# A change to a kernel

A Trainium2 kernel in raw Bass. Each change is traced through the code before it is run; then its result is given, and at the end why.

## The inputs

From the reference program:

~~~python
kernel_name = 'mk_decoder_preln_d1_seqx_r4_f8b758'
~~~

The reference program's inputs, by name, type and shape:

~~~text
x: float32 [16, 128, 256]
ctx_512: float32 [16, 128, 128]
L0_attn_w_qkv: float32 [3072, 256]
L0_attn_w_proj: float32 [256, 1024]
L0_attn_b_proj: float32 [256]
L0_xattn_Wq: float32 [256, 1024]
L0_xattn_Wk: float32 [128, 1024]
L0_xattn_Wv: float32 [128, 1024]
L0_xattn_Wo: float32 [1024, 256]
L0_xattn_bo: float32 [256]
L0_ffn_wi_w: float32 [1024, 256]
L0_ffn_wo_w: float32 [256, 1024]
L0_ffn_lora_As: float32 [8, 16, 256]
L0_ffn_lora_Bs: float32 [8, 1024, 16]
L0_ffn_top_k_indices: int32 [2]
L0_ffn_top_k_values: float32 [2]
~~~

## The kernel

This version passes the check below. Parts that the changes do not touch are left out, as marked.

~~~python
import numpy as np
import concourse.bass as bass
from concourse import mybir
from concourse.alu_op_type import AluOpType as ALU
F32 = mybir.dt.float32
F32R = mybir.dt.float32r
BF16 = mybir.dt.bfloat16
I16 = mybir.dt.int16
I32 = mybir.dt.int32
ACT = mybir.ActivationFunctionType
AX = mybir.AxisListType.X
P = 128
B, NT, D = 16, 128, 256
H, DH = 16, 64
E = H * DH
F = 1024
CTX = 128
RANK = 16
GB = 4
G = B // GB
TOK = GB * NT
KD = D // P
NP = H // 2
NF = F // P
FIX = 4096.0
GROW = 1.0 + 2.0 ** -22
LOW = -(8.0 * FIX - 1.0)
EPS = 1e-5
def sbuf_map(nc):
    state = {"at": (nc.sbuf_base + 63) // 64 * 64}
    def place(name, shape, dtype, at=None):
        nbytes = int(np.prod(shape[1:])) * mybir.dt.size(dtype)
        nbytes = (nbytes + 31) // 32 * 32
        if at is None:
            at = state["at"]
            state["at"] = at + nbytes
        return nc.alloc_sbuf_tensor_at(name, list(shape), dtype, offset=at), at, at + nbytes
    return place, state
def block_index(s):
    return 4 * s if s < 4 else 16 + 2 * (s - 4)
BLOCKS = block_index(8)
def build(nc, x, ctx, w_qkv, w_proj, b_proj, Wq, Wk, Wv, Wo, bo, wi_w, wo_w, lora_As, lora_Bs,
          top_i, top_v, out):
    place, mem = sbuf_map(nc)
    def sb(name, shape, dtype, at=None):
        return place(name, shape, dtype, at)[0]
    x_sb = sb("x_sb", [P, B, D], F32)
    region_a = mem["at"]
    wqkvT_hi = sb("wqkvT_hi", [P, KD, 3 * E], F32R)
    wqkvT_lo = sb("wqkvT_lo", [P, KD, 3 * E], F32R)
    wpT_hi = sb("wpT_hi", [P, NP, D], F32R)
    wpT_lo = sb("wpT_lo", [P, NP, D], F32R)
    region_b = mem["at"]
    wq_hi = sb("wq_hi", [P, KD, E], F32R)
    wq_lo = sb("wq_lo", [P, KD, E], F32R)
    wk_hi = sb("wk_hi", [P, E], F32R)
    wk_lo = sb("wk_lo", [P, E], F32R)
    wv_hi = sb("wv_hi", [P, E], F32R)
    wv_lo = sb("wv_lo", [P, E], F32R)
    wo_hi = sb("wo_hi", [P, NP, D], F32R)
    wo_lo = sb("wo_lo", [P, NP, D], F32R)
    wqkv_raw, _, nxt = place("wqkv_raw", [P, 3 * NP, D], F32, at=region_b)
    wp_raw, _, nxt = place("wp_raw", [P, KD, E], F32, at=nxt)
    raw_b = sb("raw_b", [P, E], F32)
    xn = sb("xn", [P, GB, D], F32)
    xnT_hi = sb("xnT_hi", [P, KD, TOK], F32R)
    xnT_lo = sb("xnT_lo", [P, KD, TOK], F32R)
    v_sb = sb("v_sb", [P, GB, E], F32)
    q_sb = sb("q_sb", [P, 2, TOK], F32)
    k_sb = sb("k_sb", [P, 2, TOK], F32)
    e_sb = sb("e_sb", [P, 2, 8, NT], F32)
    p_int = sb("p_int", [P, 8, NT], I16)
    s_sgn = sb("s_sgn", [P, 2, TOK], BF16)
    o_sgn = sb("o_sgn", [P, TOK], BF16)
    aT_sb = sb("aT_sb", [P, 8, NT], F32)
    oT_hi = sb("oT_hi", [P, TOK], F32R)
    oT_lo = sb("oT_lo", [P, TOK], F32R)
    sgn = sb("sgn", [P, 2, TOK], BF16)
    ri = sb("ri", [P, 2, TOK], I16)
    near0 = sb("near0", [P, 2, TOK], F32)
    si = sb("si", [P, 2, TOK], I16)
    oi = sb("oi", [P, TOK], I16)
    zi = sb("zi", [P, TOK], I16)
    ident = sb("ident", [P, P], F32)
    ident_b = sb("ident_b", [P, P], BF16)
    bias_a = sb("bias_a", [P, D], F32)
    bn_st = sb("bn_st", [P, GB, 6], F32)
    mv = sb("mv", [P, GB, 2], F32)
    veps = sb("veps", [P, GB], F32)
    rstd = sb("rstd", [P, GB], F32)
    mhalf = sb("mhalf", [P, GB], F32)
    sums = sb("sums", [P, 8], F32)
    rsum = sb("rsum", [P, 2, 8], F32)
    rsc = sb("rsc", [P, 8], F32)
    mx = sb("mx", [P, 8], F32)
    neg_max = sb("neg_max", [P, 8], F32)
    bias_b = sb("bias_b", [P, D], F32)
    growth = sb("growth", [P, 8], F32)
    top_sb = sb("top_sb", [P, 2], F32)
    ctx_sb, _, nxt = place("ctx_sb", [P, GB, CTX], F32, at=region_a)
    cT_hi, _, nxt = place("cT_hi", [P, TOK], F32R, at=nxt)
    cT_lo, _, nxt = place("cT_lo", [P, TOK], F32R, at=nxt)
    p_f, _, nxt = place("p_f", [P, 8, NT], F32, at=nxt)
    wi_raw, _, nxt = place("wi_raw", [P, NF, D], F32, at=nxt)
    wd_raw, _, nxt = place("wd_raw", [P, KD, F], F32, at=nxt)
    lb_raw, _, nxt = place("lb_raw", [P, NF, 2, RANK], F32, at=nxt)
    lb1, _, nxt = place("lb1", [P, NF, 3, 2, RANK], F32, at=nxt)
    lb2, _, nxt = place("lb2", [P, NF, 3, 2, RANK], F32, at=nxt)
    la_raw, _, nxt = place("la_raw", [2 * RANK, D], F32, at=nxt)
    idx_sb, _, nxt = place("idx_sb", [1, 2], I32, at=nxt)
    hid0, _, nxt = place("hid0", [P, 2, TOK], F32, at=nxt)
    relu1, _, nxt = place("relu1", [P, TOK], F32, at=nxt)
    hid, _, nxt = place("hid", [P, TOK], F32, at=nxt)
    lowT, _, nxt = place("lowT", [96, TOK], F32R, at=nxt)
    assert nxt <= region_a + 4 * KD * 3 * E * 2
    lb1T, _, nxt = place("lb1T", [96, F], F32R, at=nxt)
    lb2T, _, nxt = place("lb2T", [96, F], F32R, at=nxt)
    laT_hi, _, nxt = place("laT_hi", [P, KD, P], F32R, at=nxt)
    laT_lo, _, nxt = place("laT_lo", [P, KD, P], F32R, at=nxt)
    oT2_hi, _, nxt = place("oT2_hi", [P, TOK], F32R, at=nxt)
    oT2_lo, _, nxt = place("oT2_lo", [P, TOK], F32R, at=nxt)
    assert nxt <= region_b
    tile_hi, tile_lo = (oT_hi, oT2_hi), (oT_lo, oT2_lo)
    wiT_hi, _, nxt = place("wiT_hi", [P, KD, F], F32R, at=region_b)
    wiT_lo, _, nxt = place("wiT_lo", [P, KD, F], F32R, at=nxt)
    wdT_hi, _, nxt = place("wdT_hi", [P, NF, D], F32R, at=nxt)
    wdT_lo, _, nxt = place("wdT_lo", [P, NF, D], F32R, at=nxt)
    assert nxt <= region_b + 4 * 8 * E
    assert mem["at"] <= nc.sbuf_usable_end, mem["at"] - nc.sbuf_usable_end
    banks = [nc.alloc_psum_tensor(f"bank{i}", [P, 512], F32) for i in range(8)]
    y_ps = banks[0:2]
    proj_ps = banks[2:4]
    s_ps = banks[4:6]
    t_ps = banks[6]
    o_ps = banks[7]
    one_ps = banks[2]
    pT_ps = (banks[3], banks[6])
    low_ps = banks[2]
    up_ps = banks[4:8]
    def sem(name):
        return nc.alloc_semaphore(name)
    ld_x0, ld_xr, ld_wq, ld_wk, ld_wv, ld_wp, ld_b = (
        sem(n) for n in ("ld_x0", "ld_xr", "ld_wq", "ld_wk", "ld_wv", "ld_wp", "ld_b"))
    ld_wq2, out_done = sem("ld_wq2"), sem("out_done")
    ld_raw, ld_bhi, ld_bb = sem("ld_raw"), sem("ld_bhi"), sem("ld_bb")
    ld_ctx, ld_cw, ld_idx, ld_top = sem("ld_ctx"), sem("ld_cw"), sem("ld_idx"), sem("ld_top")
    wb_lo, g_tick = sem("wb_lo"), sem("g_tick")
    b_cT, b_chi, b_clo, b_blk, b_q, b_k, b_v = (
        sem(n) for n in ("b_cT", "b_chi", "b_clo", "b_blk", "b_q", "b_k", "b_v"))
    b_S, b_mx, b_nm, b_e, b_rs, b_p, b_T = (sem(n) for n in ("b_S", "b_mx", "b_nm", "b_e", "b_rs", "b_p", "b_T"))
    b_pT, b_av, b_ohi, b_olo, b_pj = (sem(n) for n in ("b_pT", "b_av", "b_ohi", "b_olo", "b_pj"))
    b_z, b_x = sem("b_z"), sem("b_x")
    g_lb, cw_T, cw_hi, cw_lo = sem("g_lb"), sem("cw_T"), sem("cw_hi"), sem("cw_lo")
    c_t, c_thi, c_tlo, c_u, c_u2 = (sem(n) for n in ("c_t", "c_thi", "c_tlo", "c_u", "c_u2"))
    c_g0, c_r1, c_g, c_ghi, c_glo, c_dn, c_x = (sem(n) for n in ("c_g0", "c_r1", "c_g", "c_ghi", "c_glo", "c_dn", "c_x"))
    g_const, g_rstd = sem("g_const"), sem("g_rstd")
    w_T, w_hi, w_lo = sem("w_T"), sem("w_hi"), sem("w_lo")
    idb = sem("idb")
    ln_bn, ln_mv, ln_xn, ln_T, ln_hi, ln_lo = (sem(n) for n in ("ln_bn", "ln_mv", "ln_xn", "ln_T", "ln_hi", "ln_lo"))
    g_veps = sem("g_veps")
    a_blk, a_sgn, a_ri, a_fx = sem("a_blk"), sem("a_sgn"), sem("a_ri"), sem("a_fx")
    a_S, a_ssgn, a_si, a_clip, a_e = (sem(n) for n in ("a_S", "a_ssgn", "a_si", "a_clip", "a_e"))
    a_rs, a_rsc, a_p, a_T, a_aT = (sem(n) for n in ("a_rs", "a_rsc", "a_p", "a_T", "a_aT"))
    a_av, a_osgn, a_oi, a_ohi, a_olo, a_pj = (sem(n) for n in ("a_av", "a_osgn", "a_oi", "a_ohi", "a_olo", "a_pj"))
    a_z, a_zn, a_zi, a_zf, a_x = (sem(n) for n in ("a_z", "a_zn", "a_zi", "a_zf", "a_x"))
    def wait(eng, s, value):
        if isinstance(value, int) and value <= 0:
            return
        eng.wait_ge(s, value)
    PREP = []
    for sec in range(3):
        for half in range(2):
            for kt in range(KD):
                PREP.append(("qkv", sec * 8 + half * 4, kt))
    for et in range(0, NP, 2):
        PREP.append(("proj", et, None))
    PREP_BANKS = [banks[i] for i in (0, 1, 2, 3, 4, 5, 6, 7, 0, 1, 6, 7, 0, 1, 0, 1)]
    PREP_PARTS = [range(0, 8), range(8, 10), range(10, 14), range(14, len(PREP))]
    B_CHUNKS = [(Wq.rearrange("(t p) e -> p t e", p=P)[:, i, :], wq_hi[:, i, :], wq_lo[:, i, :]) for i in range(KD)]
    B_CHUNKS += [(Wk, wk_hi[:, :], wk_lo[:, :]), (Wv, wv_hi[:, :], wv_lo[:, :])]
    B_CHUNKS += [(Wo.rearrange("(t p) d -> p t d", p=P)[:, 4 * i:4 * i + 4, :], wo_hi[:, 4 * i:4 * i + 4, :],
                  wo_lo[:, 4 * i:4 * i + 4, :]) for i in range(2)]
    C_PREP = [("la", 0, None)] + [("up", t, kt) for t in (0, 4) for kt in range(KD)]
    C_PREP += [("lb1", t, None) for t in (0, 4)] + [("lb2", t, None) for t in (0, 4)]
    C_PREP += [("down", t, None) for t in range(0, NF, 2)]
    C_BANKS = [banks[i] for i in (2, 4, 5, 2, 4, 5, 4, 5, 4, 6, 7, 3, 6)]
    C_PARTS = [range(0, 6), range(6, 9), range(9, len(C_PREP))]
    with nc.Block() as block:
        @block.sync
        def _(sp):
            rows = w_qkv.rearrange("(t p) d -> p t d", p=P)
            sp.dma_start(wqkv_raw[:, 0:4, :], rows[:, 0:4, :]).then_inc(ld_wq, 16)
            sp.dma_start(x_sb[:, 0:GB, :], x[0:GB].rearrange("b p d -> p b d")).then_inc(ld_x0, 16)
            sp.dma_start(wqkv_raw[:, 4:8, :], rows[:, 4:8, :]).then_inc(ld_wq2, 16)
            for i, s_ in ((1, ld_wk), (2, ld_wv)):
                sp.dma_start(wqkv_raw[:, 8 * i:8 * i + 8, :], rows[:, 8 * i:8 * i + 8, :]).then_inc(s_, 16)
            sp.dma_start(wp_raw[:, :, :], w_proj.rearrange("(t p) e -> p t e", p=P)).then_inc(ld_wp, 16)
            for g in range(1, G):
                sp.dma_start(x_sb[:, g * GB:(g + 1) * GB, :],
                             x[g * GB:(g + 1) * GB].rearrange("b p d -> p b d")).then_inc(ld_xr, 16)
            sp.dma_start(bias_a[:, :], b_proj.partition_broadcast(P)).then_inc(ld_b, 16)
            sp.dma_start(bias_b[:, :], bo.partition_broadcast(P)).then_inc(ld_bb, 16)
            sp.dma_start(top_sb[:, :], top_v.partition_broadcast(P)).then_inc(ld_top, 16)
            sp.wait_ge(w_lo, len(PREP))
            for n, (src, hi, lo) in enumerate(B_CHUNKS):
                wait(sp, wb_lo, n)
                dst = raw_b[:, :] if len(src.shape) == 2 else raw_b[:, :].rearrange("p (a d) -> p a d", d=src.shape[2])
                sp.dma_start(dst, src).then_inc(ld_raw, 16)
            sp.wait_ge(a_blk, BLOCKS * G)
            sp.dma_start(idx_sb[:, :], top_i.rearrange("(a k) -> a k", a=1)).then_inc(ld_idx, 16)
            for g in range(G):
                wait(sp, b_cT, g)
                sp.dma_start(ctx_sb[:, :, :], ctx[g * GB:(g + 1) * GB].rearrange("b p d -> p b d")).then_inc(ld_ctx, 16)
                if g == 0:
                    sp.dma_start(wi_raw[:, :, :], wi_w.rearrange("(t p) d -> p t d", p=P)).then_inc(ld_cw, 16)
                    sp.dma_start(wd_raw[:, :, :], wo_w.rearrange("(t p) f -> p t f", p=P)).then_inc(ld_cw, 16)
                    sp.wait_ge(ld_idx, 16)
                    for k in range(2):
                        expert = sp.value_load(idx_sb[0:1, k:k + 1], min_val=0, max_val=lora_As.shape[0] - 1)
                        sp.dma_start(la_raw[k * RANK:(k + 1) * RANK, :],
                                     lora_As[bass.ds(expert, 1), :, :].rearrange("a r d -> (a r) d")).then_inc(ld_cw, 16)
                        sp.dma_start(lb_raw[:, :, k, :],
                                     lora_Bs[bass.ds(expert, 1), :, :].rearrange("a (t p) r -> p (a t) r", p=P)).then_inc(ld_cw, 16)
            for n in range(2 * G):
                sp.wait_ge(c_x, n + 1)
                sp.dma_start(out[2 * n:2 * n + 2].rearrange("b p d -> p b d"),
                             x_sb[:, 2 * n:2 * n + 2, :]).then_inc(out_done, 16)
            sp.wait_ge(out_done, 16 * 2 * G)
        @block.gpsimd
        def _(pool):
            nc.gpsimd.memset(ident[:, :], 0.0).then_inc(g_const, 1)
            nc.gpsimd.memset(mhalf[:, :], -0.5).then_inc(g_const, 1)
            nc.gpsimd.memset(growth[:, :], FIX * GROW).then_inc(g_const, 1)
            pool.wait_ge(g_const, 3)
            nc.gpsimd.affine_select(out=ident[:, :], in_=ident[:, :], compare_op=ALU.not_equal, fill=1.0,
                                    base=0, pattern=[[-1, P]], channel_multiplier=1).then_inc(g_const, 1)
            def inv_std(n):
                wait(pool, ln_mv, n + 1)
                nc.gpsimd.sem_inc(g_tick, 1)
                nc.gpsimd.tensor_scalar(veps[:, :], mv[:, :, 1], EPS, None, ALU.add).then_inc(g_veps, 1)
                wait(pool, g_veps, n + 1)
                nc.gpsimd.tensor_tensor(rstd[:, :], veps[:, :], mhalf[:, :], ALU.pow).then_inc(g_rstd, 1)
            def a_weights(n, half):
                wait(pool, a_rs, n + 1)
                nc.gpsimd.tensor_tensor(rsc[:, :], rsum[:, half, :], growth[:, :], ALU.mult).then_inc(a_rsc, 1)
                wait(pool, a_T, n)
                wait(pool, a_rsc, n + 1)
                nc.gpsimd.sem_inc(g_tick, 1)
                for t in range(8):
                    i = nc.gpsimd.tensor_scalar(p_int[:, t, :], e_sb[:, half, t, :], rsc[:, t:t + 1], -0.5,
                                                ALU.mult, ALU.add)
                i.then_inc(a_p, 1)
            def a_add_rows(g, j):
                wait(pool, a_zf, 2 * (g - 1) + j + 1)
                nc.gpsimd.sem_inc(g_tick, 1)
                xx = x_sb[:, bass.ds((g - 1) * GB + 2 * j, 2), :].rearrange("p a d -> p (a d)")
                nc.gpsimd.tensor_tensor(xx, xx, raw_b[:, j * TOK:(j + 1) * TOK], ALU.add).then_inc(a_x, 1)
            def a_slot(g, s, first=False):
                if not (first and s == 0):
                    a_weights(NP * g + s - 1, (s - 1) % 2)
                if not first and s in (5, 7):
                    a_add_rows(g, (s - 5) // 2)
                if s == 2:
                    inv_std(g + 1)
            inv_std(0)
            nc.gpsimd.sem_inc(a_x, 2)
            for s in range(NP):
                a_slot(0, s, first=True)
                if s == 2:
                    pool.wait_ge(w_lo, len(PREP))
                    for src, hi, lo in B_CHUNKS:
                        nc.gpsimd.dma_start(hi, src).then_inc(ld_bhi, 16)
                if s == 3:
                    pool.wait_ge(ld_bhi, 16 * len(B_CHUNKS))
                for n in ((), (), (), (0,), (1,), (2,), (3,), (4, 5))[s]:
                    _, hi, lo = B_CHUNKS[n]
                    raw = raw_b[:, :] if len(hi.shape) == 2 else raw_b[:, :].rearrange("p (a d) -> p a d", d=hi.shape[2])
                    pool.wait_ge(ld_raw, 16 * (n + 1))
                    nc.gpsimd.tensor_tensor(lo, raw, hi.bitcast(F32), ALU.subtract).then_inc(wb_lo, 1)
            with pool.Fori(1, G) as g:
                for s in range(NP):
                    a_slot(g, s)
            a_weights(NP * G - 1, 1)
            def b_weights(n, half):
                wait(pool, b_rs, n + 1)
                wait(pool, b_T, n)
                nc.gpsimd.sem_inc(g_tick, 1)
                for t in range(8):
                    i = nc.gpsimd.tensor_scalar(p_f[:, t, :], e_sb[:, half, t, :], rsum[:, half, t:t + 1], 0.0, ALU.mult, ALU.add)
                i.then_inc(b_p, 1)
            def b_slot(g, s, first=False):
                if first and s in (5, 7):
                    a_add_rows(G, (s - 5) // 2)
                if not (first and s == 0):
                    b_weights(NP * g + s - 1, (s - 1) % 2)
                if s == 4:
                    inv_std(G + g + 1)
            for s in range(NP):
                b_slot(0, s, first=True)
                if s == 1:
                    pool.wait_ge(ld_cw, 16 * 6)
                    nc.gpsimd.memset(lb1[:, :, :, 1, :], 0.0).then_inc(g_lb, 1)
                    for j in range(3):
                        nc.gpsimd.tensor_copy(lb1[:, :, j, 0, :], lb_raw[:, :, 0, :]).then_inc(g_lb, 1)
                        nc.gpsimd.tensor_scalar(lb2[:, :, j, 0, :], lb_raw[:, :, 0, :], -1.0, 0.0, ALU.mult,
                                                ALU.add).then_inc(g_lb, 1)
                        nc.gpsimd.tensor_copy(lb2[:, :, j, 1, :], lb_raw[:, :, 1, :]).then_inc(g_lb, 1)
            with pool.Fori(1, G) as g:
                for s in range(NP):
                    b_slot(g, s)
            b_weights(NP * G - 1, 1)
            pool.wait_ge(b_z, 2 * G)
            pool.wait_ge(b_x, 2 * G - 2)
            nc.gpsimd.sem_inc(g_tick, 1)
            for j in range(2):
                xx = x_sb[:, (G - 1) * GB + 2 * j:(G - 1) * GB + 2 * j + 2, :].rearrange("p a d -> p (a d)")
                nc.gpsimd.tensor_tensor(xx, xx, near0[:, j, :], ALU.add).then_inc(b_x, 1)
            for g in range(G):
                inv_std(2 * G + g + 1)
        @block.tensor
        def _(pe):
            def split3(out_, w_pair, m_pair, first, last, **kw):
                (wh, wl), (mh, ml) = w_pair, m_pair
                pe.matmul(out_, wl, mh, start=first, stop=False, **kw)
                pe.matmul(out_, wh, ml, start=False, stop=False, **kw)
                return pe.matmul(out_, wh, mh, start=False, stop=last, **kw)
            def a_weights_T(part):
                for n in part:
                    what, t, kt = PREP[n]
                    if what == "qkv":
                        if t % 8 == 0 and kt == 0:
                            pe.wait_ge((ld_wq, ld_wk, ld_wv)[t // 8], 16)
                        elif t == 4 and kt == 0:
                            pe.wait_ge(ld_wq2, 16)
                    elif t == 0:
                        pe.wait_ge(ld_wp, 16)
                    wait(pe, w_lo, n - 7 if n < 10 else n - 3 if n < 14 else n - 1)
                    for j in range(4):
                        if what == "qkv":
                            src = wqkv_raw[:, t + j, kt * P:(kt + 1) * P]
                        else:
                            src = wp_raw[:, j % 2, (t + j // 2) * P:(t + j // 2 + 1) * P]
                        last = pe.transpose(PREP_BANKS[n][:, j * P:(j + 1) * P], src, ident[:, :])
                    last.then_inc(w_T, 1)
            pe.wait_ge(g_const, 4)
            a_weights_T(PREP_PARTS[0])
            def normed_T(n, prev_reads):
                wait(pe, ln_xn, n + 1)
                prev_reads()
                for kt in range(KD):
                    for b in range(GB):
                        last = pe.transpose(proj_ps[kt][:, b * P:(b + 1) * P], xn[:, b, kt * P:(kt + 1) * P],
                                            ident[:, :])
                    last.then_inc(ln_T, 1)
            def a_block(g, m, w0, moving_tokens):
                if m < 2:
                    wait(pe, ln_lo, 2 * g + 2)
                else:
                    wait(pe, a_ri, BLOCKS * g + m - 1)
                ps = proj_ps[m % 2]
                for kt in range(KD):
                    if moving_tokens:
                        wp = [w[:, kt, w0:w0 + P] for w in (wqkvT_hi, wqkvT_lo)]
                        mp = [t[:, kt, :] for t in (xnT_hi, xnT_lo)]
                    else:
# ... lines 366 to 370 left out
            def a_transpose(n):
                wait(pe, a_p, n + 1)
                wait(pe, a_aT, n)
                for t in range(8):
                    last = pe.transpose(t_ps[:, t * 64:(t + 1) * 64].bitcast(BF16),
                                        p_int[:, t, :].bitcast(BF16), ident_b[:, :])
                last.then_inc(a_T, 1)
            def a_attend(n, p, v_count):
                wait(pe, a_aT, n + 1)
                wait(pe, a_fx, v_count)
                wait(pe, a_oi, n)
                for b in range(GB):
                    for hh in range(2):
                        h0 = (2 * p + hh) * DH
                        last = pe.matmul(o_ps[hh * DH:(hh + 1) * DH, b * P:(b + 1) * P], v_sb[:, b, h0:h0 + DH],
                                         aT_sb[:, GB * hh + b, :], start=True, stop=True)
                last.then_inc(a_av, 1)
            def project_out(n, p, ready, done, weights, y_free, batches=range(GB)):
                wait(pe, ready, n + 1)
                if p == 0:
                    wait(pe, *y_free)
                for b in batches:
                    first = p == 0 and b % 2 == 0
                    last = split3(y_ps[b // 2][:, (b % 2) * D:(b % 2 + 1) * D],
                                  [t[:, b * P:(b + 1) * P] for t in (oT_hi, oT_lo)],
                                  [w[:, p, :] for w in weights], first, p == NP - 1, skip_group_check=True)
                if GB - 1 in batches:
                    last.then_inc(done, 1)
            def a_scores(n, s, blk):
                wait(pe, a_fx, blk)
                wait(pe, a_si, 2 * n)
                for b in range(GB):
                    for hh in range(2):
                        last = pe.matmul(s_ps[hh][:, b * P:(b + 1) * P],
                                         q_sb[hh * DH:(hh + 1) * DH, s % 2, b * P:(b + 1) * P],
                                         k_sb[hh * DH:(hh + 1) * DH, s % 2, b * P:(b + 1) * P],
                                         start=True, stop=True)
                        if b == GB - 1:
                            last.then_inc(a_S, 1)
# ... lines 410 to 472 left out
            def b_transpose(n):
                wait(pe, b_p, n + 1)
                if isinstance(n, int) and n == 0:
                    wait(pe, a_aT, NP * G)
                wait(pe, b_pT, n)
                for hh in range(2):
                    for b in range(GB):
                        last = pe.transpose(pT_ps[hh][:, b * P:(b + 1) * P], p_f[:, GB * hh + b, :], ident[:, :])
                last.then_inc(b_T, 1)
            def b_attend(n, p, v_count):
                wait(pe, b_pT, n + 1)
                wait(pe, b_v, v_count)
                if isinstance(n, int) and n == 0:
                    wait(pe, a_oi, NP * G)
                wait(pe, b_olo, n)
                for b in range(GB):
                    for hh in range(2):
                        h0 = (2 * p + hh) * DH
                        last = pe.matmul(o_ps[hh * DH:(hh + 1) * DH, b * P:(b + 1) * P], v_sb[:, b, h0:h0 + DH],
                                         aT_sb[:, GB * hh + b, :], start=True, stop=True)
                last.then_inc(b_av, 1)
# ... lines 494 to 516 left out
                def transposes():
                    if first and s < 2:
                        a_transpose(NP * G + s - 2)
                    if lag2:
                        if s == 0:
                            wait(pe, ln_lo, 2 * (G + g) + 2)
                        b_transpose(n - 2)
                def project(batches=range(GB)):
                    if first and s < 3:
                        project_out(NP * G + s - 3, NP + s - 3, a_olo, a_pj, (wpT_hi, wpT_lo), None, batches)
                    else:
                        project_out(n - 3, (s - 3) % NP, b_olo, b_pj, (wo_hi, wo_lo),
                                    (a_z, 2 * G) if first else (b_z, 2 * g), batches)
                def attend():
                    if first and s < 2:
                        a_attend(NP * G + s - 2, NP + s - 2, BLOCKS * (G - 1) + block_index(3) + 4)
                    if lag2:
                        p = (s - 2) % NP
                        gg = g if s >= 2 else g - 1
                        b_attend(n - 2, p, 8 * gg + (4 if p < 4 else 8))
# ... lines 537 to 568 left out
                        def free():
                            wait(pe, b_k, n + 1)
                            wait(pe, b_pT, n - 1)
# ... lines 572 to 591 left out
                            last = pe.transpose(C_BANKS[n][0:96, j * P:(j + 1) * P], src, ident[:, :])
                        elif j < KD:
                            last = pe.transpose(C_BANKS[n][:, j * 32:(j + 1) * 32], la_raw[:, j * P:(j + 1) * P],
                                                ident[0:32, 0:32])
                    last.then_inc(cw_T, 1)
            for s in range(2):
                b_slot(G, s, drain=True)
                if s == 0:
                    pe.wait_ge(g_lb, 10)
                    pe.wait_ge(b_e, NP * G)
                c_weights(C_PARTS[s])
            def c_slot(g, s, first=False, drain=False):
                n = NF * g + s
                def up():
                    wait(pe, c_r1, n - 3)
                    u = up_ps[s % 4]
                    for kt in range(KD):
                        split3(u[:, :], [w[:, kt, s * P:(s + 1) * P] for w in (wiT_hi, wiT_lo)],
                               [t[:, kt, :] for t in (xnT_hi, xnT_lo)], kt == 0, False)
                    wait(pe, c_tlo, g + 1)
                    pe.matmul(u[:, :], lb1T[:, s * P:(s + 1) * P], lowT[:, :], start=False, stop=True).then_inc(c_u, 1)
                if first and s == 2:
                    wait(pe, cw_lo, len(C_PREP))
                if not drain and s > 0:
                    up()
                if s == NF - 1:
                    normed_T(2 * G + g + 1, lambda: wait(pe, c_tlo, g + 1))
                if not (first and s < 1) and not (drain and s >= 1):
                    p = (s - 1) % NF
                    wait(pe, c_g0, n)
                    pe.matmul(up_ps[p % 4][:, :], lb2T[:, p * P:(p + 1) * P], lowT[:, :], start=False, stop=True,
                              skip_group_check=True).then_inc(c_u2, 1)
                if not (first and s < 3):
                    p = (s - 3) % NF
                    wait(pe, c_glo, n - 2)
                    if p == 0 and first:
                        wait(pe, b_z, 2 * G)
                    elif p == 0:
                        wait(pe, c_x, 2 * g)
                    for b in range(GB):
                        last = split3(y_ps[b // 2][:, (b % 2) * D:(b % 2 + 1) * D],
                                      [t[p % 2][:, b * P:(b + 1) * P] for t in (tile_hi, tile_lo)],
                                      [w[:, p, :] for w in (wdT_hi, wdT_lo)], p == 0 and b % 2 == 0, p == NF - 1,
                                      skip_group_check=True)
                    last.then_inc(c_dn, 1)
                if s == 0 and not drain:
                    wait(pe, ln_lo, 2 * (2 * G + g) + 2)
                    if first:
                        pe.wait_ge(cw_lo, 4)
                    for kt in range(KD):
                        last = split3(low_ps[:, :], [w[:, kt, :] for w in (laT_hi, laT_lo)],
                                      [t[:, kt, :] for t in (xnT_hi, xnT_lo)], kt == 0, kt == KD - 1)
                    last.then_inc(c_t, 1)
                    if first:
                        b_slot(G, 2, drain=True)
                        pe.wait_ge(b_pT, NP * G)
                        pe.wait_ge(b_olo, NP * G)
                        c_weights(C_PARTS[2])
                        pe.wait_ge(cw_lo, 9)
                    up()
            for s in range(NF):
                c_slot(0, s, first=True)
            with pe.Fori(1, G) as g:
                for s in range(NF):
                    c_slot(g, s)
            for s in range(3):
                c_slot(G, s, drain=True)
        @block.scalar
        def _(act):
            def a_weights_high(part):
                for n in part:
                    what, t, kt = PREP[n]
                    act.wait_ge(w_T, n + 1)
                    if what == "qkv":
                        dst = wqkvT_hi[:, kt, t * P:t * P + 512]
                    else:
                        dst = wpT_hi[:, t:t + 2, :].rearrange("p a d -> p (a d)")
                    nc.scalar.activation(dst, PREP_BANKS[n][:, :], ACT.Copy,
                                         scale=FIX * GROW if what == "qkv" else 1.0).then_inc(w_hi, 1)
            a_weights_high(PREP_PARTS[0])
            def xnT_high(n):
                for kt in range(KD):
                    wait(act, ln_T, 2 * n + kt + 1)
                    nc.scalar.copy(xnT_hi[:, kt, :], proj_ps[kt][:, :]).then_inc(ln_hi, 1)
            def sign_of(g, m):
                wait(act, a_blk, BLOCKS * g + m + 1)
                wait(act, a_ri, BLOCKS * g + m - 1)
                nc.scalar.activation(sgn[:, m % 2, :], proj_ps[m % 2][:, :], ACT.Sign).then_inc(a_sgn, 1)
            def a_weightsT(n):
                wait(act, a_T, n + 1)
                wait(act, a_av, n)
                nc.scalar.activation(aT_sb[:, :, :].rearrange("p a t -> p (a t)"), t_ps[:, :].bitcast(I16),
                                     ACT.Copy, scale=GROW / FIX).then_inc(a_aT, 1)
            def a_exp(n, half, i):
                if i == 0:
                    wait(act, a_p, n - 1)
                    wait(act, a_rs, n)
                wait(act, a_clip, 2 * n + 1 + i)
                for j in range(4):
                    t = 4 * i + j
                    last = nc.scalar.activation(e_sb[:, half, t, :], si[:, i, j * P:(j + 1) * P], ACT.Exp,
                                                scale=1.0 / FIX, accum_out=sums[:, t:t + 1])
                last.then_inc(a_e, 1)
            def a_out_sign(n):
                wait(act, a_av, n + 1)
                wait(act, a_oi, n)
                nc.scalar.activation(o_sgn[:, :], o_ps[:, :], ACT.Sign).then_inc(a_osgn, 1)
            def a_slot(g, s, first=False):
                n = NP * g + s
                base = block_index(s)
                sign_of(g, base)
                sign_of(g, base + 1)
                if first and s in (1, 2):
                    a_weights_high(PREP_PARTS[s + 1])
                lag2 = not (first and s < 2)
                if lag2:
                    a_weightsT(n - 2)
                if not (first and s == 0):
                    a_exp(n - 1, (s - 1) % 2, 0)
                    if s == NP - 1:
                        xnT_high(g + 1)
                    a_exp(n - 1, (s - 1) % 2, 1)
                if lag2:
                    a_out_sign(n - 2)
                if s < 4:
                    sign_of(g, base + 2)
                    sign_of(g, base + 3)
                for i in range(2):
                    wait(act, a_S, 2 * n + i + 1)
                    wait(act, a_si, 2 * n + i - 1)
                    nc.scalar.activation(s_sgn[:, i, :], s_ps[i][:, :], ACT.Sign).then_inc(a_ssgn, 1)
            xnT_high(0)
            a_weights_high(PREP_PARTS[1])
            for s in range(NP):
                a_slot(0, s, first=True)
            with act.Fori(1, G) as g:
                for s in range(NP):
                    a_slot(g, s)
            def b_slot(g, s, first=False, drain=False):
                n = NP * g + s
                lag2 = not (first and s < 2) and not (drain and s >= 2)
                if not drain:
                    if s == 0:
                        wait(act, b_cT, g + 1)
                        nc.scalar.copy(cT_hi[:, :], one_ps[:, :]).then_inc(b_chi, 1)
                    if first and s == 0:
                        a_weightsT(NP * G - 2)
                    wait(act, b_S, 2 * n - 2)
                    wait(act, b_blk, BLOCKS * g + block_index(s) + 1)
                    if first and s < 2:
                        wait(act, a_S, 2 * (NP * G + s) - 2)
                    nc.scalar.copy(q_sb[:, s % 2, :], one_ps[:, :]).then_inc(b_q, 1)
                if first and s == 1:
                    a_weightsT(NP * G - 1)
                if first and s == 0:
                    a_exp(NP * G - 1, 1, 0)
                    a_exp(NP * G - 1, 1, 1)
                if (not (first and s == 0)) and not (drain and s >= 1):
                    if first and s in (1, 2):
                        wait(act, a_p, NP * G - 2 + s)
                    wait(act, b_p, n - 2)
                    wait(act, b_rs, n - 1)
                    for hh in range(2):
                        wait(act, b_nm, 2 * n - 1 + hh)
                        for t in range(GB * hh, GB * hh + GB):
                            last = nc.scalar.activation(e_sb[:, (s - 1) % 2, t, :], s_ps[hh][:, (t % 4) * P:(t % 4 + 1) * P], ACT.Exp,
                                                        bias=neg_max[:, t:t + 1], scale=DH ** -0.5,
                                                        accum_out=sums[:, t:t + 1])
                    last.then_inc(b_e, 1)
                if first and s < 2:
                    a_out_sign(NP * G + s - 2)
                if lag2:
                    wait(act, b_av, n - 1)
                    if first and s == 2:
                        wait(act, a_pj, NP * G)
                    wait(act, b_pj, n - 2)
                    nc.scalar.copy(oT_hi[:, :], o_ps[:, :]).then_inc(b_ohi, 1)
                if s == NP - 1:
                    xnT_high(G + g + 1)
            for s in range(NP):
                b_slot(0, s, first=True)
            with act.Fori(1, G) as g:
                for s in range(NP):
                    b_slot(g, s)
            def c_weights(part):
                for n in part:
                    what, t, kt = C_PREP[n]
                    act.wait_ge(cw_T, n + 1)
                    bank = C_BANKS[n]
                    if what == "up":
                        last = nc.scalar.copy(wiT_hi[:, kt, t * P:t * P + 512], bank[:, :])
                    elif what == "down":
                        last = nc.scalar.copy(wdT_hi[:, t:t + 2, :].rearrange("p a d -> p (a d)"), bank[:, :])
                    elif what in ("lb1", "lb2"):
                        last = nc.scalar.copy((lb1T if what == "lb1" else lb2T)[:, t * P:t * P + 512], bank[0:96, :])
                    else:
                        for j in range(4):
                            last = nc.scalar.copy(laT_hi[:, :, 32 * j:32 * j + 32],
                                                  bank[:, 0:64].rearrange("p (k r) -> p k r", k=KD))
                    last.then_inc(cw_hi, 1)
            for s in range(2):
                b_slot(G, s, drain=True)
                c_weights(C_PARTS[s])
            def c_slot(g, s, first=False, drain=False):
                n = NF * g + s
                if s == NF - 1:
                    xnT_high(2 * G + g + 1)
                if not (first and s < 1) and not (drain and s >= 1):
                    p = (s - 1) % NF
                    wait(act, c_u2, n)
                    wait(act, c_g, n - 1)
                    nc.scalar.activation(relu1[:, :], up_ps[p % 4][:, :], ACT.Relu).then_inc(c_r1, 1)
                if s == 0 and not drain:
                    wait(act, c_t, g + 1)
                    nc.scalar.copy(lowT[:, :], low_ps[0:96, :]).then_inc(c_thi, 1)
                    if first:
                        c_weights(C_PARTS[2])
                if not (first and s < 1) and not (drain and s >= 1):
                    wait(act, c_g, n)
                    if first and s == 1:
                        wait(act, b_pj, NP * G)
                    wait(act, c_dn, n - 2)
                    nc.scalar.copy(tile_hi[p % 2][:, :], hid[:, :]).then_inc(c_ghi, 1)
            for s in range(NF):
                c_slot(0, s, first=True)
            with act.Fori(1, G) as g:
                for s in range(NF):
                    c_slot(g, s)
            c_slot(G, 0, drain=True)
        @block.vector
        def _(dve):
            V = nc.vector
            def norm_stats(n, g, batches=range(GB)):
                for b in batches:
                    i = V.bn_stats(bn_st[:, b, :], x_sb[:, bass.ds(g * GB + b, 1), :].rearrange("p a d -> p (a d)"))
                if GB - 1 in batches:
                    i.then_inc(ln_bn, 1)
            def add_rows(gp, j, z, done):
                xx = x_sb[:, bass.ds(gp * GB + 2 * j, 2), :].rearrange("p a d -> p (a d)")
                V.tensor_tensor(xx, xx, z, ALU.add).then_inc(done, 1)
            def norm_moments():
                for b in range(GB):
                    i = V.bn_aggr(mv[:, b, :], bn_st[:, b, :])
                i.then_inc(ln_mv, 1)
            def norm_apply(n, g, T_count, batches=range(GB)):
                wait(dve, T_count[0], T_count[1])
                wait(dve, g_rstd, n + 1)
                for b in batches:
                    i = V.tensor_scalar(xn[:, b, :], x_sb[:, bass.ds(g * GB + b, 1), :].rearrange("p a d -> p (a d)"),
                                        mv[:, b, 0:1], rstd[:, b:b + 1], ALU.subtract, ALU.mult)
                if GB - 1 in batches:
                    i.then_inc(ln_xn, 1)
# ... lines 844 to 850 left out
            def a_weights_low(part):
                for n in part:
                    what, t, kt = PREP[n]
                    dve.wait_ge(w_hi, n + 1)
                    if what == "qkv":
                        hi, lo = (w[:, kt, t * P:t * P + 512] for w in (wqkvT_hi, wqkvT_lo))
                    else:
                        hi, lo = (w[:, t:t + 2, :].rearrange("p a d -> p (a d)") for w in (wpT_hi, wpT_lo))
                    V.scalar_tensor_tensor(lo, PREP_BANKS[n][:, :], FIX * GROW if what == "qkv" else 1.0,
                                           hi.bitcast(F32), ALU.mult, ALU.subtract).then_inc(w_lo, 1)
            a_weights_low(PREP_PARTS[0])
            def xnT_low(n):
                for kt in range(KD):
                    wait(dve, ln_hi, 2 * n + kt + 1)
                    V.tensor_tensor(xnT_lo[:, kt, :], proj_ps[kt][:, :], xnT_hi[:, kt, :].bitcast(F32),
                                    ALU.subtract).then_inc(ln_lo, 1)
            def fix_blocks(g, m, dsts, scales):
                for i in range(2):
                    wait(dve, a_sgn, BLOCKS * g + m + i + 1)
                    wait(dve, a_fx, BLOCKS * g + m + i - 1)
                    V.scalar_tensor_tensor(ri[:, i, :], sgn[:, i, :], -0.5, proj_ps[i][:, :],
                                           ALU.mult, ALU.add).then_inc(a_ri, 1)
                for i in range(2):
                    wait(dve, a_ri, BLOCKS * g + m + i + 1)
                    V.tensor_scalar(dsts[i], ri[:, i, :], LOW, scales[i], ALU.max, ALU.mult).then_inc(a_fx, 1)
            def qk(g, s, n):
                wait(dve, a_S, 2 * n - 2)
                m = block_index(s)
                fix_blocks(g, m, (q_sb[:, s % 2, :], k_sb[:, s % 2, :]), (GROW / (FIX * DH ** 0.5), 1.0))
            def a_out(n):
                wait(dve, a_osgn, n + 1)
                wait(dve, a_olo, n)
                V.scalar_tensor_tensor(oi[:, :], o_sgn[:, :], -0.5, o_ps[:, :], ALU.mult, ALU.add).then_inc(a_oi, 1)
                wait(dve, a_oi, n + 1)
                wait(dve, a_pj, n)
                V.tensor_scalar(oT_hi[:, :], oi[:, :], 1.0, None, ALU.mult).then_inc(a_ohi, 1)
                wait(dve, a_ohi, n + 1)
                V.tensor_tensor(oT_lo[:, :], oi[:, :], oT_hi[:, :].bitcast(F32), ALU.subtract).then_inc(a_olo, 1)
            def a_recip(n, half):
                wait(dve, a_e, 2 * n + 2)
                wait(dve, a_rsc, n - 1)
                V.reciprocal(rsum[:, half, :], sums[:, :]).then_inc(a_rs, 1)
            def y_out(g):
                wait(dve, a_pj, NP * g)
                dve.wait_ge(wb_lo, len(B_CHUNKS))
                wait(dve, a_x, 2 * g)
                bias = bias_a[:, :].rearrange("p (a d) -> p a d", a=1).broadcast_to([P, 2, D])
                for j in range(2):
                    V.tensor_tensor(raw_b[:, j * TOK:(j + 1) * TOK].rearrange("p (a d) -> p a d", a=2),
                                    y_ps[j][:, :].rearrange("p (a d) -> p a d", a=2), bias, ALU.add).then_inc(a_z, 1)
            def fix_y(g, j, part):
                z, near = raw_b[:, j * TOK:(j + 1) * TOK], near0[:, j, :]
                count = 2 * (g - 1) + j + 1
                if part == 0:
                    wait(dve, a_z, count)
                    V.tensor_scalar(near, z, 0.5, -0.5, ALU.min, ALU.max).then_inc(a_zn, 1)
                    wait(dve, a_zn, count)
                    wait(dve, a_zf, count - 1)
                    V.scalar_tensor_tensor(zi[:, :], z, GROW, near, ALU.mult, ALU.subtract).then_inc(a_zi, 1)
                else:
                    wait(dve, a_zi, count)
                    V.tensor_scalar(z, zi[:, :], LOW, 1.0 / FIX, ALU.max, ALU.mult).then_inc(a_zf, 1)
            def between_groups(g, s, first):
                if s == 1:
                    norm_stats(g + 1, (g + 1) % G)
                if s == 2:
                    norm_moments()
                if not first:
                    for slot, j, part in ((3, 0, 0), (4, 0, 1), (6, 1, 0), (7, 1, 1)):
                        if s == slot:
                            fix_y(g, j, part)
                if s in (4, 5):
                    norm_apply(g + 1, (g + 1) % G, (ln_T, 2 * g + 2), (0, 1) if s == 4 else (2, 3))
            def a_slot(g, s, first=False):
# ... lines 925 to 931 left out
                if first and s == 1:
                    dve.wait_ge(ld_b, 16)
                    dve.wait_ge(ld_xr, 16 * (G - 1))
                    V.tensor_scalar(bias_a[:, :], bias_a[:, :], FIX, None, ALU.mult).then_inc(idb, 1)
                between_groups(g, s, first)
                if s == NP - 1:
# ... lines 938 to 951 left out
                for i in range(2):
                    wait(dve, a_ssgn, 2 * n + i + 1)
                    V.scalar_tensor_tensor(si[:, i, :], s_sgn[:, i, :], -0.5, s_ps[i][:, :], ALU.mult,
                                           ALU.add).then_inc(a_si, 1)
                for i in range(2):
# ... lines 957 to 966 left out
            def b_v_rows(g, s, i):
                j = 2 * s + i
                wait(dve, b_blk, BLOCKS * g + block_index(s) + 2 + 2 * i)
                V.tensor_copy(v_sb[:, j % 4, 512 * (j // 4):512 * (j // 4) + 512], one_ps[:, :]).then_inc(b_v, 1)
            def b_k_rows(g, s):
                n = NP * g + s
                if isinstance(n, int) and n < 2:
                    wait(dve, a_S, 2 * (NP * G + s) - 2)
                wait(dve, b_S, 2 * n - 2)
                wait(dve, b_blk, BLOCKS * g + block_index(s) + (3 if s < 4 else 2))
                V.tensor_copy(k_sb[:, s % 2, :], one_ps[:, :]).then_inc(b_k, 1)
            def b_slot(g, s, first=False, drain=False):
# ... lines 979 to 990 left out
                if (not (first and s == 0)) and not (drain and s >= 1):
                    for hh in range(2):
                        wait(dve, b_S, 2 * n - 1 + hh)
                        half = slice(GB * hh, GB * hh + GB)
                        V.reduce_max(mx[:, half], s_ps[hh][:, :].rearrange("p (a t) -> p a t", a=GB), AX).then_inc(b_mx, 1)
                    for hh in range(2):
                        half = slice(GB * hh, GB * hh + GB)
                        wait(dve, b_mx, 2 * n - 1 + hh)
                        V.tensor_scalar(neg_max[:, half], mx[:, half], -DH ** -0.5, None, ALU.mult).then_inc(b_nm, 1)
                if lag2:
                    wait(dve, b_T, n - 1)
# ... lines 1002 to 1023 left out
                if (not (first and s == 0)) and not (drain and s >= 1):
                    wait(dve, b_e, n)
                    if first and s in (1, 2):
                        wait(dve, a_rsc, NP * G - 2 + s)
                    wait(dve, b_p, n - 2)
                    V.reciprocal(rsum[:, (s - 1) % 2, :], sums[:, :]).then_inc(b_rs, 1)
                if not drain and s < 4:
                    b_v_rows(g, s, 1)
# ... lines 1032 to 1086 left out
            def c_slot(g, s, first=False, drain=False):
# ... lines 1088 to 1102 left out
                if not (first and s < 1) and not (drain and s >= 1):
                    p = (s - 1) % NF
                    wait(dve, c_r1, n)
                    wait(dve, c_glo, n - 1)
                    V.scalar_tensor_tensor(hid[:, :], relu1[:, :], top_sb[:, 1:2], hid0[:, p % 2, :], ALU.mult,
                                           ALU.add).then_inc(c_g, 1)
                if not drain and s == 0:
# ... lines 1110 to 1127 left out
            def c_expert0(g, s, n):
                wait(dve, c_u, n + 1)
                wait(dve, c_g, n - 1)
                V.tensor_scalar(hid0[:, s % 2, :], up_ps[s % 4][:, :], 0.0, top_sb[:, 0:1], ALU.max,
                                ALU.mult).then_inc(c_g0, 1)
            for s in range(NF):
                c_slot(0, s, first=True)
# ... lines 1135 to 1139 left out
INPUTS = ["x", "ctx_512", "L0_attn_w_qkv", "L0_attn_w_proj", "L0_attn_b_proj", "L0_xattn_Wq", "L0_xattn_Wk",
          "L0_xattn_Wv", "L0_xattn_Wo", "L0_xattn_bo", "L0_ffn_wi_w", "L0_ffn_wo_w", "L0_ffn_lora_As",
          "L0_ffn_lora_Bs", "L0_ffn_top_k_indices", "L0_ffn_top_k_values"]
def kernel(**inputs):
# ... lines 1144 to 1147 left out
    for name in INPUTS:
        a = np.ascontiguousarray(inputs[name])
        arrays[f"in_{name}"] = a
        args.append(nc.dram_tensor(f"in_{name}", a.shape, mybir.dt.from_np(a.dtype), kind="ExternalInput").ap())
    out = nc.dram_tensor("out", (B, NT, D), F32, kind="ExternalOutput").ap()
# ... lines 1153 to 1156 left out
~~~

## The check

Each version is built for the chip and then run in the instruction-level simulator with its race detector on. The run must end, and the outputs must be finite and agree with the reference within bounds. A version can fail by a data race, a semaphore race, a deadlock, NaN or inf, wrong values, a read of memory that it has not written, or a refusal by the build. The simulator fills memory that was never written with NaN and refuses most reads of bytes that still belong to an earlier tile. The race detector takes semaphore waits and drains, with what follows from them, as order. Queue order serves between TensorE's matmuls and transposes, except in the row-tile case below; on another engine it does not order a compute instruction's write after an earlier compute instruction's read, whatever the distance. It also counts as data races, when nothing orders them, two engines on one PSUM bank and 32-partition quadrant, reads included; two matmuls from different row tiles of one tiling mode into one bank and quadrant; and two Pool instructions in which different Q7 cores both read or both write the same 16 partitions, the cores being counted from each operand's start partition. A wait on an engine's compute instruction covers its earlier compute instructions. Most reads of SBUF or PSUM bytes last written under another tensor's name are refused, padding included.

## Change 1, to the kernel above

~~~diff
--- before.py
+++ after.py
@@ -91,7 +91,7 @@
     mhalf = sb("mhalf", [P, GB], F32)
     sums = sb("sums", [P, 8], F32)
     rsum = sb("rsum", [P, 2, 8], F32)
-    rsc = sb("rsc", [P, 8], F32)
+    rsc = sb("rsc", [P, 2, 8], F32)
     mx = sb("mx", [P, 8], F32)
     neg_max = sb("neg_max", [P, 8], F32)
     bias_b = sb("bias_b", [P, D], F32)
@@ -242,12 +242,13 @@
                 nc.gpsimd.tensor_tensor(rstd[:, :], veps[:, :], mhalf[:, :], ALU.pow).then_inc(g_rstd, 1)
             def a_weights(n, half):
                 wait(pool, a_rs, n + 1)
-                nc.gpsimd.tensor_tensor(rsc[:, :], rsum[:, half, :], growth[:, :], ALU.mult).then_inc(a_rsc, 1)
+                wait(pool, a_p, n - 1)
+                nc.gpsimd.tensor_tensor(rsc[:, half, :], rsum[:, half, :], growth[:, :], ALU.mult).then_inc(a_rsc, 1)
                 wait(pool, a_T, n)
                 wait(pool, a_rsc, n + 1)
                 nc.gpsimd.sem_inc(g_tick, 1)
                 for t in range(8):
-                    i = nc.gpsimd.tensor_scalar(p_int[:, t, :], e_sb[:, half, t, :], rsc[:, t:t + 1], -0.5,
+                    i = nc.gpsimd.tensor_scalar(p_int[:, t, :], e_sb[:, half, t, :], rsc[:, half, t:t + 1], -0.5,
                                                 ALU.mult, ALU.add)
                 i.then_inc(a_p, 1)
             def a_add_rows(g, j):
@@ -704,13 +705,13 @@
                 if first and s in (1, 2):
                     a_weights_high(PREP_PARTS[s + 1])
                 lag2 = not (first and s < 2)
+                if not (first and s == 0):
+                    for i in range(2):
+                        a_exp(n - 1, (s - 1) % 2, i)
                 if lag2:
                     a_weightsT(n - 2)
-                if not (first and s == 0):
-                    a_exp(n - 1, (s - 1) % 2, 0)
-                    if s == NP - 1:
-                        xnT_high(g + 1)
-                    a_exp(n - 1, (s - 1) % 2, 1)
+                if s == NP - 1:
+                    xnT_high(g + 1)
                 if lag2:
                     a_out_sign(n - 2)
                 if s < 4:
~~~

### Trace

1. The diff, hunk by hunk.
 - `rsc` becomes `[P, 2, 8]` F32: 64 bytes per partition instead of 32.
 - `a_weights` gains `wait(pool, a_p, n - 1)`, writes `rsc[:, half, :]`, and the eight scalings read `rsc[:, half, t:t + 1]`. Semaphores: `a_rs`, `a_p`, `a_rsc`, `a_T`, `g_tick`.
 - The ACT `a_slot` issues both `a_exp(n - 1, ...)` calls before `a_weightsT(n - 2)`. `xnT_high(g + 1)` at s = 7 now follows both exps and `a_weightsT`. Buffers: `si`, `e_sb`, `sums`, `aT_sb`, `xnT_hi`; banks 6, 2 and 3.

2. Space, since the kernel is nearly full.
 - `x_sb` 16384, qkv weights 49152, wpT 16384 and the cross weights 49152 give 131072.
 - `raw_b`, `xn` and the two xnT give 147456; `v_sb` 163840; q and k 172032; `e_sb` 180224; `p_int` 182272.
 - `s_sgn` 184320, `o_sgn` 185344, `aT_sb` 189440, oT pair 193536, `sgn` 195584, `ri` 197632, `near0` 201728, `si` 203776, `oi` and `zi` 205824.
 - The identities give 206592, `bias_a` 207616 and `bn_st` 207712. `mv`, `veps`, `rstd`, `mhalf` and `sums` give 207872, `rsum` 207936, `rsc` 208000, `mx` and `neg_max` 208064, `bias_b` 209088, `growth` and `top_sb` 209152.
 - The Trainium skill's SBUF page gives about 208 KiB usable, 212992 bytes. About 3840 bytes remain before the base offset, and the growth is 32. The overlays placed from `region_a` and `region_b` do not move, because `rsc` lies after both.

3. Operands. `rsc[:, half, :]` is [P, 8] like `rsum[:, half, :]` and `growth`. `rsc[:, half, t:t + 1]` is a [P, 1] F32 scalar in SBUF, the same form as before and the same form as `rsum[:, half, t:t + 1]` in `b_weights`. `half` is a Python integer: `(s - 1) % 2`, or 1 in the call after the loop. No other printed line names `rsc`.

4. Is the half consistent with n? At slot s, n = 8g + s - 1. For s = 0 in a loop trip, n = 8g - 1 is odd and half = (-1) % 2 = 1. For s = 1, n is even and half = 0. The last call is n = 31 with half 1. Halves alternate across trip boundaries too.

5. Pool, read after write on `rsc`. The product increments `a_rsc` to n + 1, and `wait(pool, a_rsc, n + 1)` precedes the scalings. The GPSIMD page says consecutive Pool instructions are no barrier between cores; this explicit wait gives the order, and all operands start at partition 0.

6. Pool, write after read on `rsc`. Why did one buffer suffice before? `a_rs` at n + 1 needed exp(n), which stood behind `a_weightsT(n - 1)`, hence `a_T` at n and `a_p` at n. The new ACT order removes that chain, so the product for n may start while the scalings of n - 1 still read. Those use the other half. The same half was last read by the scalings of n - 2, whose last one makes `a_p` = n - 1.
 - n = 0: the wait value is -1 and is skipped; n = 1: value 0, skipped. Each is the first write of its half.
 - n = 2: `a_p` >= 1, so the scalings of 0 are over.
 - n = 15: `a_p` >= 14, so 13 is over. n = 31: `a_p` >= 30, so 29 is over.
 A wait on the last scaling covers the seven before it. Closed.

7. The scalings of n overwrite `p_int`. `wait(pool, a_T, n)` still stands before them and covers the transposes of n - 1, so the single `p_int` is safe.

8. ACT, exp moved earlier: `e_sb`. exp(n - 1) in slot n overwrites half (n - 1) % 2, last read by scalings n - 3. `a_exp` called with n - 1 waits `a_p` >= n - 2, exactly the completion of weights n - 3. Slot 3: exp(2) waits `a_p` >= 1, so weights 0 are done with half 0. Slot 31: exp(30) waits `a_p` >= 29, so weights 28 are done. Slots 1 and 2 make first uses. The old transitive order was not needed.

9. `sums` is single. exp(n - 1) waits `a_rs` >= n - 1, so the reciprocal of n - 2 has read it. The wait sits in the i = 0 call, and i = 1 follows on the same engine; the wait also orders the i = 1 writes.

10. `rsum`. The reciprocal of n waits `a_rsc` >= n - 1, so product n - 2 has read the same half. That product may now complete before scalings n - 3 would formerly have allowed, but scalings never read `rsum`. In phase B, s = 1 rewrites half 0 after `a_rsc` >= 31 (product 30), and s = 2 rewrites half 1 after 32 (product 31). Both hold.

11. What else did `a_e` imply through `a_weightsT(n - 2)`? That call waits `a_av` >= n - 2. The previous slot's `a_out_sign(n - 3)`, still ahead of exp(n - 1), waits `a_av` >= n - 2 as well, so the attention order carried to DVE is unchanged. The lost part is `a_T` >= n - 1. Consumers of that state have own waits: `a_transpose` waits `a_aT`, `a_attend` waits `a_aT`, and the Pool scalings wait `a_T`.

12. Can the new ACT order deadlock? exp(n - 1) needs `a_clip` up to 2n, after `s_sgn` from the end of ACT slot n - 1, and `a_rs` >= n - 1, from exp(n - 2) in that slot. It needs `a_p` >= n - 2: weights n - 3 need `a_T` >= n - 3, whose transposes need `a_aT` >= n - 4, from ACT slot n - 2. None waits on `a_weightsT(n - 2)`. In turn `a_weightsT(n - 2)` needs `a_T` >= n - 1, so weights n - 2, so `a_rs` >= n - 1 and `a_T` >= n - 2, so `a_aT` >= n - 3, from ACT slot n - 1. No cycle in printed lines. The DVE slot body and its order around `a_recip` are partly left out.

13. `xnT_high` at s = 7. It waits `ln_T` per kt and reads banks 2 and 3. The signs of blocks 22 and 23 precede it as before. `xnT_low` waits `ln_hi`, and exp(n - 1, i = 1) does not wait on it, so delaying it behind that exp makes no cycle. Next-group blocks m = 0 and 1 wait `ln_lo`. The condition moved out of `not (first and s == 0)`, which is always true at s = 7, so `ln_hi` counts are unchanged.

14. Handover to phase B. `b_slot(0, 0)` keeps `a_weightsT(30)` before exp(31), and `b_slot(0, 1)` keeps `a_weightsT(31)` before the first B exp. That gives `a_T` 32, `a_p` 32 and `a_rs` 32, protecting `sums` as before. exp(30) now precedes `a_weightsT(29)` in slot 31; both are issued once.

15. Semaphore counts: no increment is added or dropped. `a_p`, `a_rsc`, `a_aT`, `a_e` and `ln_hi` each keep one producing engine and increasing targets.

16. Forecast: pass. The riskiest new access is the write of `rsc[:, half, :]` without the old chain through `a_weightsT`; `wait(pool, a_p, n - 1)` closes it for the same half, and the second half closes it for the scalings in flight. The remaining risk lies in the left-out DVE slot lines.

Verdict before the run: it passes the check (chance of passing: 90 in 100).

### Result

The version passed the check. It also gave the right result on a Trainium2 chip.

## Why change 1 passed

A near version failed with a data race:

~~~text
RaceCondition: Single-core race (core 0)
WRITE(rsc_94) without proper synchronization with prior op READ(rsc_94) which is Pool instruction #13, but this WRITE is only synchronized with Pool instructions through #12.
Prior Instruction I-238 :  PL TensorScalarPtr out=[dt.int16@p_int_72_set:[[1024, 128], [1, 128]]] in=[dt.float32@e_sb_71_set:[[2048, 128], [1, 128]], dt.float32@rsc_94_set:[[8, 128], [1, 1]], -0.5] op0=AluOpType.mult reverse0=False op1=AluOpType.add reverse1=False apply_transpose=False is_tensor_scalar_addr=False is_scalar_tensor_tensor=False is_tensor_tensor_scan=False negate_second_output=False 
[cut]
~~~

From that version to this one:

~~~diff
--- before.py
+++ after.py
@@ -92,5 +92,5 @@
     sums = sb("sums", [P, 8], F32)
     rsum = sb("rsum", [P, 2, 8], F32)
-    rsc = sb("rsc", [P, 8], F32)
+    rsc = sb("rsc", [P, 2, 8], F32)
     mx = sb("mx", [P, 8], F32)
     neg_max = sb("neg_max", [P, 8], F32)
@@ -243,10 +243,11 @@
             def a_weights(n, half):
                 wait(pool, a_rs, n + 1)
-                nc.gpsimd.tensor_tensor(rsc[:, :], rsum[:, half, :], growth[:, :], ALU.mult).then_inc(a_rsc, 1)
+                wait(pool, a_p, n - 1)
+                nc.gpsimd.tensor_tensor(rsc[:, half, :], rsum[:, half, :], growth[:, :], ALU.mult).then_inc(a_rsc, 1)
                 wait(pool, a_T, n)
                 wait(pool, a_rsc, n + 1)
                 nc.gpsimd.sem_inc(g_tick, 1)
                 for t in range(8):
-                    i = nc.gpsimd.tensor_scalar(p_int[:, t, :], e_sb[:, half, t, :], rsc[:, t:t + 1], -0.5,
+                    i = nc.gpsimd.tensor_scalar(p_int[:, t, :], e_sb[:, half, t, :], rsc[:, half, t:t + 1], -0.5,
                                                 ALU.mult, ALU.add)
                 i.then_inc(a_p, 1)
~~~

The version passes because the exps moved ahead of `a_weightsT(n - 2)` no longer leave the product of n writing the `rsc` bytes that the scalings of n - 1 may still be reading.

Before the change, `wait(pool, a_rs, n + 1)` reached exp(n). That exp was queued on ACT behind `a_weightsT(n - 1)`, whose `wait(act, a_T, n + 1)` becomes `a_T` >= n. The transposes counted there had waited for `a_p` >= n, so the scalings of n - 1 were over. The reorder removes that chain.

The near version kept one `rsc` of step 8, and the message reports a write of `rsc_94` not ordered after I-238, a Pool scaling that reads it. The pair is likely the product of one n against a scaling of the n before. The writing instruction and its n are not printed.

`rsc[:, half, :]` sends consecutive products to different halves. The scalings of n - 2, which used the same half, are covered by `wait(pool, a_p, n - 1)`. By the printed code that order also follows from `wait(act, a_p, n - 1)` inside exp(n), through `a_e` and `a_rs`. The second half is therefore the decisive part, and the Pool wait states the rest explicitly (half without the wait: not run).

The rule comes from the check: off TensorE, queue order does not order a compute instruction's write after an earlier compute instruction's read.

The trace in hindsight. The forecast was right. Step 6 decided it: it found the chain that the reorder removes and the half that replaces it.

Step 12 is false in two slot numbers. "`a_aT` >= n - 4, from ACT slot n - 2" should be slot n - 3, since that count is reached by `a_weightsT(n - 5)`. "`a_aT` >= n - 3, from ACT slot n - 1" should be slot n - 2, by `a_weightsT(n - 4)`. Both true slots are earlier, so the no-cycle finding stands.

Step 6 also left out that exp(n) itself carries `a_p` >= n - 1.

Step 12 rested partly on left-out DVE lines. The pass settles that doubt for the simulator, and the reported chip run gave the right result too.

To carry over. When work on one engine is moved ahead of a wait, list the single buffers on other engines that were guarded only through that wait. For each, check that something replaces the lost order, as here a second half and a completion count that covers the last readers of the same half.
